# A change to a kernel

A Trainium2 kernel in raw Bass. Each change is traced through the code before it is run; then its result is given, and at the end why.

## The inputs

From the reference program:

~~~python
kernel_name = 'mk_conv_seq_d1_conv_nchw512_a3f8e4'
_drawn_inputs = setup_inputs
def setup_inputs(seed: int = 0):
    np.random.seed(seed)
    _w = jnp.asarray
    def _rec_inputs():
        import jax
        import jax.numpy as jnp
        _gk = jax.random.key(seed)
        x = -9.26e-05 + 0.9999 * jax.random.normal(jax.random.fold_in(_gk, 1), (8, 512, 96, 96), jnp.float32)
        return x
    x = _rec_inputs()
    def _L0_conv_setup():
        import jax, jax.numpy as jnp
        import numpy as np
        NEG_INF = -jnp.inf
        key = jax.random.key(seed)
        ks = jax.random.split(key, 8)
        B, C, H, W = (8, 512, 96, 96)
        IC = max(1, C // 8)
        s = 1.0 / np.sqrt(C)
        x = jax.random.normal(ks[0], (B, C, H, W), dtype=jnp.float32)
        Wq = jax.random.normal(ks[1], (IC, C), dtype=jnp.float32) * s
        bq = jax.random.normal(ks[2], (IC,), dtype=jnp.float32) * s
        Wk = jax.random.normal(ks[3], (IC, C), dtype=jnp.float32) * s
        bk = jax.random.normal(ks[4], (IC,), dtype=jnp.float32) * s
        Wv = jax.random.normal(ks[5], (C, C), dtype=jnp.float32) * s
        bv = jax.random.normal(ks[6], (C,), dtype=jnp.float32) * s
        gamma = jnp.full((1,), 0.5, dtype=jnp.float32)
        return {'x': x, 'Wq': Wq, 'bq': bq, 'Wk': Wk, 'bk': bk, 'Wv': Wv, 'bv': bv, 'gamma': gamma}
    _L0_conv_all = _L0_conv_setup()
    _L0_conv_in = {k: v for k, v in _L0_conv_all.items() if k in ('Wq', 'bq', 'Wk', 'bk', 'Wv', 'bv', 'gamma', )}
    del _L0_conv_all
    return {
        "x": x,
        "L0_conv_Wq": _L0_conv_in["Wq"],
        "L0_conv_bq": _L0_conv_in["bq"],
        "L0_conv_Wk": _L0_conv_in["Wk"],
        "L0_conv_bk": _L0_conv_in["bk"],
        "L0_conv_Wv": _L0_conv_in["Wv"],
        "L0_conv_bv": _L0_conv_in["bv"],
        "L0_conv_gamma": _L0_conv_in["gamma"],
    }
def setup_inputs(seed=0):
    import zlib
    import numpy as np
    out = dict(_drawn_inputs(seed))
    spreads = {}
    factors = {'L0_conv_bk': 8.0, 'L0_conv_bv': 2.693}
    for name, (base, spread) in spreads.items():
        noise = np.random.default_rng([zlib.crc32(name.encode()), seed]).standard_normal(out[name].shape)
        drawn = base * np.exp(spread * noise) if base else spread * noise
        out[name] = jnp.asarray(drawn.astype(out[name].dtype))
    for name, factor in factors.items():
        out[name] = (out[name] * factor).astype(out[name].dtype)
    return out
~~~

## The kernel

This version passes the check below.

~~~python
from contextlib import ExitStack
import numpy as np
import concourse.bass as bass
from concourse import mybir
F32 = mybir.dt.float32
F32R = mybir.dt.float32r
ALU = mybir.AluOpType
ACT = mybir.ActivationFunctionType
AX_X = mybir.AxisListType.X
P = 128
MASKED = -3.0e38
BANK = 512
def build_program(nc, x, wkq_t, bias_kq, wv_t, bv, gamma, ident, diag, out):
    B, C, H, W = x.shape
    kq_kept_out = nc.dram_tensor("keys_queries", (B, P, H * W), F32).ap()
    values = nc.dram_tensor("values", (B, C // P, H * W, P), F32).ap()
    cross_attention(nc, x, wkq_t, bias_kq, wv_t, bv, gamma, ident, diag, kq_kept_out, values, out)
def cross_attention(nc, x, wkq_t, bias_kq, wv_t, bv_d, gamma_d, ident_d, diag_d, keys_queries, values, out):
    B, C, H, W = x.shape
    KT = C // P
    CT = C // P
    IC = wkq_t.shape[1] // 2
    BP = 2 * P
    NB = H * W // BP
    R = 4
    RW = R * W
    NG = H // R
    CH = 2 * R
    NCH = H // CH
    NU = H // R
    UNITS = CT * 2 * NU
    SLOTS = 12
    HALF = SLOTS // 2
    SPLIT = 8
    AHEAD = SLOTS - 1
    EXP_FIRST, EXP_LAST = 1, 7
    NORM_FIRST = 9
    PASS_FIRST = 12
    PER_CT = (NB - PASS_FIRST) // CT
    GAP = 2 * NU // PER_CT
    HELD = NB - PER_CT
    YR = 2 * R
    NY = H // YR
    KQ_PIECES = 10
    assert H == W and NB * BP == H * W and UNITS % SLOTS == 0 and PASS_FIRST + PER_CT * CT == NB
    assert 6 * RW <= (HALF - 1) * R * P and 3 * KT * BP == HALF * R * P and CT % 2 == 0 and NCH == 12 and NG % 2 == 0 and HELD % KQ_PIECES == 0
    with ExitStack() as ctx:
        def sb(name, shape, dt=F32):
            return ctx.enter_context(nc.sbuf_tensor(name, shape, dt))
        def sem(name):
            return ctx.enter_context(nc.semaphore(name))
        e_row = sb("e_row", [W, H, W])
        e_col = sb("e_col", [H, W, H])
        sums_of = [sb(f"sums{p}", [P, H, W]) for p in range(2)]
        w_hi = sb("w_hi", [P, KT, C], F32R)
        w_lo = sb("w_lo", [P, KT, C], F32R)
        kq_hi = sb("kq_hi", [P, KT, 2 * IC], F32R)
        kq_lo = sb("kq_lo", [P, KT, 2 * IC], F32R)
        ring_a = sb("ring_a", [P, SPLIT * R * P])
        ring_b = sb("ring_b", [P, (SLOTS - SPLIT) * R * P], F32R)
        def block_of(part, at):
            return part[:, at * R * P:at * R * P + KT * BP].rearrange("p (t n) -> p t n", t=KT)
        x_in = [sb("x_in", [P, KT, BP])[:, :, :], block_of(ring_a, HALF)]
        x_hi = [sb("x_hi", [P, KT, BP], F32R)[:, :, :], block_of(ring_b, 0)]
        x_lo = [sb("x_lo", [P, KT, BP], F32R)[:, :, :], block_of(ring_b, (SLOTS - SPLIT) // 2)]
        kq_out = sb("kq_out", [2 * IC, BP])
        v_out = [sb(f"v_out{t}", [P, C]) for t in range(2)]
        max_row = sb("max_row", [W, H])
        max_col = sb("max_col", [H, W])
        sum_row = sb("sum_row", [W, H])
        sum_col = sb("sum_col", [H, W])
        ident = sb("ident", [P, P])
        diag = sb("diag", [H, H])
        bkq = sb("bkq", [P, 1])
        bv = sb("bv", [P, CT])
        gamma = sb("gamma", [P, 1])
        gamma_bv = sb("gamma_bv", [P, CT])
        stage = ring_a
        def ring(s):
            if s < SPLIT:
                part = ring_a[0:H, s * R * P:(s + 1) * R * P]
            else:
                part = ring_b[0:H, (s - SPLIT) * R * P:(s - SPLIT + 1) * R * P].bitcast(F32)
            return part.rearrange("p (r c) -> p r c", r=R)
        def k_rows(p):
            return stage[:, p * RW:(p + 1) * RW]
        def k_cols(p):
            return stage[:, (2 + p) * RW:(3 + p) * RW]
        def q_cols(p):
            return stage[:, (4 + p) * RW:(5 + p) * RW]
        def sum_of(b, ct):
            return sums_of[(b + ct) % 2]
        def kq_of(b):
            return sums_of[(b + 1) % 2]
        def flat(t):
            return t[:, :, :].rearrange("p h w -> p (h w)")
        raw = flat(sum_of(0, 0))
        wv_raw = raw[:, 0:KT * C].rearrange("p (t o) -> p t o", t=KT)
        wkq_raw = raw[:, KT * C:KT * (C + 2 * IC)].rearrange("p (t o) -> p t o", t=KT)
        ps = ctx.enter_context(nc.psum_tensor("ps", [P, 8, BANK], F32))
        V_BANK, KQ_BANK, ROW_BANK, COL_BANK = 0, 2, 4, 6
        params_in = sem("params_in")
        wv_scaled = sem("wv_scaled")
        hi_split = sem("hi_split")
        lo_split = sem("lo_split")
        bias_scaled = sem("bias_scaled")
        x_loaded = [sem(f"x_loaded{p}") for p in range(2)]
        x_hi_done = sem("x_hi_done")
        x_lo_done = sem("x_lo_done")
        v_mm = [sem(f"v_mm{t}") for t in range(2)]
        v_kept = [sem(f"v_kept{t}") for t in range(2)]
        v_stored = [sem(f"v_stored{t}") for t in range(2)]
        kq_mm = sem("kq_mm")
        kq_kept = sem("kq_kept")
        kq_stored = sem("kq_stored")
        kq_loaded = sem("kq_loaded")
        zeros_laid = sem("zeros_laid")
        k_rows_laid = sem("k_rows_laid")
        k_cols_laid = [sem(f"k_cols_laid{p}") for p in range(2)]
        q_cols_laid = sem("q_cols_laid")
        e_row_mm = sem("e_row_mm")
        e_col_mm = sem("e_col_mm")
        e_row_kept = sem("e_row_kept")
        e_col_kept = sem("e_col_kept")
        max_done = sem("max_done")
        stat_turned = sem("stat_turned")
        joint_done = sem("joint_done")
        shifted = sem("shifted")
        exp_done = sem("exp_done")
        sum_done = sem("sum_done")
        total_done = sem("total_done")
        inv_done = sem("inv_done")
        scaled_row = sem("scaled_row")
        scaled_col = sem("scaled_col")
        p_row_turned = [sem(f"p_row_turned{p}") for p in range(2)]
        p_col_turned = [sem(f"p_col_turned{p}") for p in range(2)]
        p_row_kept = [sem(f"p_row_kept{p}") for p in range(2)]
        p_col_kept = [sem(f"p_col_kept{p}") for p in range(2)]
        v_in = [sem(f"v_in{s}") for s in range(SLOTS)]
        att_mm = sem("att_mm")
        att_kept = sem("att_kept")
        y_loaded = [sem(f"y_loaded{p}") for p in range(2)]
        out_stored = [sem(f"out_stored{r}") for r in range(NY)]
        def chunk_of(e, c):
            return e[:, c * CH:(c + 1) * CH, :]
        def blocks_before(k):
            i, rest = divmod(k - GAP // 2, GAP)
            return [PASS_FIRST + i] if rest == 0 and 0 <= i < NB - PASS_FIRST else []
        def slot(n):
            b, i = divmod(n, NB)
            return n % 2 if b == 0 or i < PASS_FIRST else 0
        had, has_next, uses = {}, {}, {}
        for p in range(2):
            those = [n for n in range(B * NB) if slot(n) == p]
            for j, n in enumerate(those):
                had[n] = those[j - 1] if j else -1
                has_next[n] = those[j + 1] if j + 1 < len(those) else None
                uses[n] = j + 1
        def held(n):
            b, i = divmod(n, NB)
            return max(b - 1, 0) * HELD + (min(i + 1, HELD) if b else 0)
        block_ = ctx.enter_context(nc.Block())
        @block_.sync
        def _(sp):
            def load_x(n):
                b, i = divmod(n, NB)
                sp.wait_ge(x_hi_done, had[n] + 1)
                sp.wait_ge(x_lo_done, had[n] + 1)
                if i == 1 and b:
                    sp.wait_ge(att_mm, (b - 1) * UNITS)
                sp.dma_start(x_in[slot(n)],
                             x[b].rearrange("(t p) h w -> p t (h w)", p=P)[:, :, i * BP:(i + 1) * BP]
                             ).then_inc(x_loaded[slot(n)], 16)
            def load_next_x(n):
                behind = has_next[n]
                if behind is not None and (behind < NB or behind % NB != 1):
                    load_x(behind)
            def store_values(n):
                b, i = divmod(n, NB)
                for t in range(2):
                    sp.wait_ge(v_kept[t], n + 1)
                    sp.dma_start(values[b].rearrange("t n c -> n t c")[i * BP + t * P:i * BP + (t + 1) * P, :, :],
                                 v_out[t][:, :].rearrange("p (t c) -> p t c", t=CT)).then_inc(v_stored[t], 16)
            def store_kq(n):
                b, i = divmod(n, NB)
                if b and i < HELD:
                    sp.wait_ge(kq_kept, n + 1)
                    sp.dma_start(keys_queries[b, :, i * BP:(i + 1) * BP], kq_out[:, :]).then_inc(kq_stored, 16)
            def landed(b, ct, r):
                sp.wait_ge(out_stored[r], (b * CT + ct + 1) * 16)
            def load_kq(b, j):
                if j == 0:
                    for r in range(NY):
                        landed(b - 1, CT - 2, r)
                    sp.wait_ge(kq_stored, b * HELD * 16)
                some = slice(j * (HELD // KQ_PIECES) * BP, (j + 1) * (HELD // KQ_PIECES) * BP)
                sp.dma_start(flat(kq_of(b))[:, some], keys_queries[b, :, some]).then_inc(kq_loaded, 16)
            def load_values(m):
                b, k = divmod(m, UNITS)
                ct, u = divmod(k, 2 * NU)
                rows, u = divmod(u, NU)
                s = m % SLOTS
                if m >= SLOTS:
                    sp.wait_ge(att_mm, m - SLOTS + 1)
                v = values[b, ct].rearrange("(h w) c -> h w c", w=W)
                if rows:
                    src = v[u * R:(u + 1) * R, :, :].rearrange("r w c -> w r c")
                else:
                    src = v[:, u * R:(u + 1) * R, :]
                sp.dma_start(ring(s), src).then_inc(v_in[s], 16)
            def load_y(b, ct, r):
                sp.dma_start(sum_of(b, ct)[:, r * YR:(r + 1) * YR, :],
                             x[b, ct * P:(ct + 1) * P, r * YR:(r + 1) * YR, :]
                             ).then_inc(y_loaded[(b + ct) % 2], 16)
            def store_y(b, ct, r):
                sp.wait_ge(att_kept, b * UNITS + ct * 2 * NU + NU + (r + 1) * (YR // R))
                sp.dma_start(out[b, ct * P:(ct + 1) * P, r * YR:(r + 1) * YR, :],
                             sum_of(b, ct)[:, r * YR:(r + 1) * YR, :]).then_inc(out_stored[r], 16)
            sp.dma_start(wv_raw, wv_t.rearrange("(t p) o -> p t o", p=P)).then_inc(params_in, 16)
            sp.dma_start(wkq_raw, wkq_t.rearrange("(t p) o -> p t o", p=P)).then_inc(params_in, 16)
            sp.dma_start(gamma[:, :], gamma_d).then_inc(params_in, 16)
            sp.dma_start(bkq[:, :], bias_kq).then_inc(params_in, 16)
            sp.dma_start(bv[:, :], bv_d).then_inc(params_in, 16)
            sp.dma_start(ident[:, :], ident_d).then_inc(params_in, 16)
            sp.dma_start(diag[:, :], diag_d).then_inc(params_in, 16)
            load_x(0)
            load_x(1)
            for n in range(NB):
                load_next_x(n)
                store_values(n)
                if n == 2:
                    sp.wait_ge(lo_split, 2)
                    for r in range(NY):
                        load_y(0, 0, r)
            for b in range(B):
                more = b + 1 < B
                next_n = (b + 1) * NB
                first = b * UNITS
                def block(i):
                    if more:
                        load_next_x(next_n + i)
                        store_values(next_n + i)
                        store_kq(next_n + i)
                if more:
                    load_x(next_n + 1)
                if b:
                    for r in range(NY):
                        landed(b - 1, CT - 1, r)
                        load_y(b, 0, r)
                block(0)
                for t in range(2):
                    sp.wait_ge(v_stored[t], (b + 1) * NB * 16)
                sp.wait_ge(e_row_mm, (b + 1) * NG)
                sp.wait_ge(e_col_mm, (b + 1) * NG)
                for m in range(HALF):
                    load_values(first + m)
                for i in range(1, PASS_FIRST):
                    block(i)
                    for r in range(2 * i - 2, min(2 * i, NY)):
                        load_y(b, 1, r)
                if more:
                    sp.wait_ge(v_mm[1], next_n + PASS_FIRST)
                    sp.wait_ge(kq_mm, next_n + PASS_FIRST)
                for m in range(HALF, AHEAD):
                    load_values(first + m)
                for k in range(UNITS):
                    ct, u = divmod(k, 2 * NU)
                    rows, u = divmod(u, NU)
                    if more:
                        for i in blocks_before(k):
                            load_next_x(next_n + i)
                    if k + AHEAD < UNITS:
                        load_values(first + k + AHEAD)
                    r, rest = divmod(u, YR // R)
                    if rest == 0 and rows and r:
                        store_y(b, ct, r - 1)
                    if rest == 0 and not rows and ct and r == 0:
                        store_y(b, ct - 1, NY - 1)
                    if rest == 1 and not rows and 0 < ct < CT - 1:
                        landed(b, ct - 1, r)
                        load_y(b, ct + 1, r)
                    if rest == 1 and not rows and more and ct == CT - 1 and 0 < r <= KQ_PIECES:
                        load_kq(b + 1, r - 1)
                    if more:
                        for i in blocks_before(k - 2):
                            store_values(next_n + i)
                            store_kq(next_n + i)
                store_y(b, CT - 1, NY - 1)
            for r in range(NY):
                landed(B - 1, CT - 1, r)
            for t in range(2):
                sp.wait_ge(v_stored[t], B * NB * 16)
        @block_.tensor
        def _(pe):
            pe.wait_ge(params_in, 7 * 16)
            pe.wait_ge(hi_split, 2)
            pe.wait_ge(lo_split, 2)
            def block(n):
                p = slot(n)
                pe.wait_ge(x_hi_done, n + 1)
                pe.wait_ge(x_lo_done, n + 1)
                for t in range(2):
                    at = slice(t * P, (t + 1) * P)
                    pe.wait_ge(v_kept[t], n)
                    i = 0
                    for k in range(KT):
                        for v, w in ((x_hi, w_hi), (x_hi, w_lo), (x_lo, w_hi)):
                            mm = nc.tensor.matmul(ps[:, V_BANK + t, 0:C], v[p][:, k, at], w[:, k, :],
                                                  start=(i == 0), stop=(i == 3 * KT - 1))
                            i += 1
                    mm.then_inc(v_mm[t], 1)
                pe.wait_ge(kq_kept, max(n - 1, 0))
                i = 0
                for k in range(KT):
                    for w, v in ((kq_hi, x_hi), (kq_hi, x_lo), (kq_lo, x_hi)):
                        mm = nc.tensor.matmul(ps[:, KQ_BANK + n % 2, 0:BP], w[:, k, :], v[p][:, k, :],
                                              start=(i == 0), stop=(i == 3 * KT - 1))
                        i += 1
                mm.then_inc(kq_mm, 1)
            def energies(b):
                pe.wait_ge(att_kept, b * UNITS)
                pe.wait_ge(kq_kept, (b + 1) * NB)
                if b:
                    pe.wait_ge(kq_loaded, b * KQ_PIECES * 16)
                kq = kq_of(b)
                for g in range(NG):
                    p, at = g % 2, b * NG + g
                    pe.wait_ge(k_rows_laid, at + 1)
                    pe.wait_ge(e_row_kept, max(at - 1, 0))
                    for r in range(R):
                        mm = nc.tensor.matmul(ps[0:W, ROW_BANK + p, r * W:(r + 1) * W], kq[:, g * R + r, :],
                                              k_rows(p)[:, r * W:(r + 1) * W], start=True, stop=True)
                    mm.then_inc(e_row_mm, 1)
                    pe.wait_ge(k_cols_laid[p], at // 2 + 1)
                    pe.wait_ge(q_cols_laid, at + 1)
                    pe.wait_ge(e_col_kept, max(at - 1, 0))
                    for r in range(R):
                        mm = nc.tensor.matmul(ps[0:H, COL_BANK + p, r * H:(r + 1) * H],
                                              q_cols(p)[:, r * H:(r + 1) * H],
                                              k_cols(p)[:, r * H:(r + 1) * H], start=True, stop=True)
                    mm.then_inc(e_col_mm, 1)
            def turn_stats(row, col):
                nc.tensor.transpose(ps[0:H, ROW_BANK, 0:W], row[:, :], ident[0:W, 0:W]).then_inc(stat_turned, 1)
                nc.tensor.transpose(ps[0:W, COL_BANK, 0:H], col[:, :], ident[0:H, 0:H]).then_inc(stat_turned, 1)
            def turn_probs(b, c):
                at = b * NCH + c
                pe.wait_ge(scaled_row, at + 1)
                for p in range(2):
                    pe.wait_ge(p_row_kept[p], at)
                    for r in range(R):
                        mm = nc.tensor.transpose(ps[0:W, ROW_BANK + p, r * W:(r + 1) * W],
                                                 e_row[:, c * CH + p * R + r, :], ident[0:W, 0:W])
                    mm.then_inc(p_row_turned[p], 1)
                pe.wait_ge(scaled_col, at + 1)
                for p in range(2):
                    pe.wait_ge(p_col_kept[p], at)
                    for r in range(R):
                        mm = nc.tensor.transpose(ps[0:H, COL_BANK + p, r * H:(r + 1) * H],
                                                 e_col[:, c * CH + p * R + r, :], ident[0:H, 0:H])
                    mm.then_inc(p_col_turned[p], 1)
            def attend(m, rows, u):
                s, bank = m % SLOTS, ROW_BANK + m % 4
                a = e_row if rows else e_col
                pe.wait_ge(v_in[s], (m // SLOTS + 1) * 16)
                pe.wait_ge(att_kept, max(m - 3, 0))
                for r in range(R):
                    mm = nc.tensor.matmul(ps[:, bank, r * W:(r + 1) * W], ring(s)[:, r, :],
                                          a[:, u * R + r, :], start=True, stop=True)
                mm.then_inc(att_mm, 1)
            for n in range(NB):
                block(n)
            for b in range(B):
                def beside(i):
                    if b + 1 < B:
                        block((b + 1) * NB + i)
                energies(b)
                beside(0)
                pe.wait_ge(max_done, (b + 1) * NG * 2)
                turn_stats(max_row, max_col)
                for i in range(EXP_FIRST, EXP_LAST + 1):
                    beside(i)
                pe.wait_ge(sum_done, (b + 1) * NCH * 2)
                turn_stats(sum_row, sum_col)
                beside(EXP_LAST + 1)
                for c in range(NCH):
                    turn_probs(b, c)
                    if c % 4 == 3:
                        beside(NORM_FIRST + c // 4)
                for p in range(2):
                    pe.wait_ge(p_row_kept[p], (b + 1) * NCH)
                    pe.wait_ge(p_col_kept[p], (b + 1) * NCH)
                for k in range(UNITS):
                    ct, u = divmod(k, 2 * NU)
                    rows, u = divmod(u, NU)
                    for i in blocks_before(k):
                        beside(i)
                    attend(b * UNITS + k, rows, u)
        @block_.scalar
        def _(act):
            act.wait_ge(params_in, 7 * 16)
            nc.scalar.activation(kq_hi[:, :, :], wkq_raw, ACT.Copy).then_inc(hi_split, 1)
            act.wait_ge(wv_scaled, 1)
            nc.scalar.activation(w_hi[:, :, :], wv_raw, ACT.Copy).then_inc(hi_split, 1)
            def split(n):
                p = slot(n)
                act.wait_ge(x_loaded[p], uses[n] * 16)
                act.wait_ge(v_mm[1], had[n] + 1)
                act.wait_ge(kq_mm, had[n] + 1)
                nc.scalar.activation(x_hi[p], x_in[p], ACT.Copy).then_inc(x_hi_done, 1)
            def block(n):
                b, i = divmod(n, NB)
                more = n + 1 < B * NB
                if more and slot(n + 1) != slot(n):
                    split(n + 1)
                act.wait_ge(v_mm[0], n + 1)
                act.wait_ge(v_stored[0], n * 16)
                nc.scalar.activation(v_out[0][:, :], ps[:, V_BANK, 0:C], ACT.Copy).then_inc(v_kept[0], 1)
                act.wait_ge(kq_mm, n + 1)
                if b and i < HELD:
                    kq = kq_out[:, :]
                    act.wait_ge(kq_stored, held(n - 1) * 16)
                else:
                    kq = flat(kq_of(b))[:, i * BP:(i + 1) * BP]
                    if b and i == HELD:
                        for r in range(NY):
                            act.wait_ge(out_stored[r], ((b - 1) * CT + CT - 1) * 16)
                nc.scalar.activation(kq, ps[:, KQ_BANK + n % 2, 0:BP],
                                     ACT.Identity, bias=bkq[:, 0:1], scale=1.0).then_inc(kq_kept, 1)
                if more and slot(n + 1) == slot(n):
                    split(n + 1)
            def lay_keys(b, g):
                p, at = g % 2, b * NG + g
                act.wait_ge(e_row_mm, max(at - 1, 0))
                nc.scalar.activation(k_rows(p)[IC:2 * IC, :],
                                     flat(kq_of(b))[0:IC, g * RW:(g + 1) * RW], ACT.Copy).then_inc(k_rows_laid, 1)
                if p == 0:
                    act.wait_ge(e_col_mm, max(at - 1, 0))
                    nc.scalar.activation(k_cols(0)[IC:2 * IC, :].rearrange("c (r h) -> c r h", r=R),
                                         kq_of(b)[0:IC, :, g * R:(g + 1) * R].rearrange("c h r -> c r h"),
                                         ACT.Copy).then_inc(k_cols_laid[0], 1)
            def energies(b):
                act.wait_ge(kq_kept, (b + 1) * NB)
                if b:
                    act.wait_ge(kq_loaded, b * KQ_PIECES * 16)
                act.wait_ge(zeros_laid, b + 1)
                lay_keys(b, 0)
                act.wait_ge(att_mm, b * UNITS)
                for g in range(NG):
                    if g + 1 < NG:
                        lay_keys(b, g + 1)
                    act.wait_ge(e_row_mm, b * NG + g + 1)
                    nc.scalar.activation(e_row[:, g * R:(g + 1) * R, :].rearrange("w h v -> w (h v)"),
                                         ps[0:W, ROW_BANK + g % 2, 0:RW], ACT.Copy).then_inc(e_row_kept, 1)
            def exps(b, c):
                for j, e in enumerate((e_row, e_col)):
                    act.wait_ge(shifted, (b * NCH + c) * 2 + j + 1)
                    nc.scalar.activation(chunk_of(e, c), chunk_of(e, c), ACT.Exp).then_inc(exp_done, 1)
            def keep_rows(b, c):
                for p in range(2):
                    act.wait_ge(p_row_turned[p], b * NCH + c + 1)
                    at = c * CH + p * R
                    nc.scalar.activation(e_row[:, at:at + R, :].rearrange("v h w -> v (h w)"),
                                         ps[0:W, ROW_BANK + p, 0:RW], ACT.Copy).then_inc(p_row_kept[p], 1)
            split(0)
            for n in range(NB):
                block(n)
            for b in range(B):
                def beside(i):
                    if b + 1 < B:
                        block((b + 1) * NB + i)
                energies(b)
                beside(0)
                c = 0
                for i in range(EXP_FIRST, EXP_LAST + 1):
                    beside(i)
                    while c * (EXP_LAST - EXP_FIRST + 1) < NCH * (i - EXP_FIRST + 1):
                        exps(b, c)
                        c += 1
                beside(EXP_LAST + 1)
                for c in range(NCH):
                    keep_rows(b, c)
                    if c % 4 == 3:
                        beside(NORM_FIRST + c // 4)
                for i in range(PASS_FIRST, NB):
                    beside(i)
        @block_.vector
        def _(dve):
            dve.wait_ge(params_in, 7 * 16)
            nc.vector.tensor_scalar(wv_raw, wv_raw, gamma[:, 0:1], None, ALU.mult).then_inc(wv_scaled, 1)
            nc.vector.tensor_scalar(gamma_bv[:, :], bv[:, :], gamma[:, 0:1], None,
                                    ALU.mult).then_inc(bias_scaled, 1)
            dve.wait_ge(hi_split, 1)
            nc.vector.tensor_tensor(kq_lo[:, :, :], wkq_raw, kq_hi[:, :, :].bitcast(F32),
                                    ALU.subtract).then_inc(lo_split, 1)
            dve.wait_ge(wv_scaled, 1)
            dve.wait_ge(hi_split, 2)
            nc.vector.tensor_tensor(w_lo[:, :, :], wv_raw, w_hi[:, :, :].bitcast(F32),
                                    ALU.subtract).then_inc(lo_split, 1)
            dve.wait_ge(bias_scaled, 1)
            def split(n):
                p = slot(n)
                dve.wait_ge(x_hi_done, n + 1)
                dve.wait_ge(v_mm[1], had[n] + 1)
                dve.wait_ge(kq_mm, had[n] + 1)
                nc.vector.tensor_tensor(x_lo[p], x_in[p], x_hi[p].bitcast(F32),
                                        ALU.subtract).then_inc(x_lo_done, 1)
            def block(n):
                if n + 1 < B * NB and slot(n + 1) != slot(n):
                    split(n + 1)
                dve.wait_ge(v_mm[1], n + 1)
                dve.wait_ge(v_stored[1], n * 16)
                nc.vector.tensor_copy(v_out[1][:, :], ps[:, V_BANK + 1, 0:C]).then_inc(v_kept[1], 1)
            def energies(b):
                dve.wait_ge(att_mm, b * UNITS)
                for g in range(NG):
                    at = b * NG + g
                    lines = slice(g * R, (g + 1) * R)
                    dve.wait_ge(e_col_mm, at + 1)
                    nc.vector.tensor_tensor(
                        e_col[:, lines, :], ps[0:H, COL_BANK + g % 2, 0:RW].rearrange("h (w g) -> h w g", w=R),
                        diag[:, :].unsqueeze(1).to_broadcast([H, R, H]), ALU.add).then_inc(e_col_kept, 1)
                    dve.wait_ge(e_row_kept, at + 1)
                    nc.vector.tensor_reduce(max_row[:, lines], e_row[:, lines, :], AX_X,
                                            ALU.max).then_inc(max_done, 1)
                    dve.wait_ge(e_col_kept, at + 1)
                    nc.vector.tensor_reduce(max_col[:, lines], e_col[:, lines, :], AX_X,
                                            ALU.max).then_inc(max_done, 1)
            def join_maxima(b):
                dve.wait_ge(stat_turned, b * 4 + 2)
                nc.vector.tensor_tensor(max_col[:, :], ps[0:H, ROW_BANK, 0:W], max_col[:, :],
                                        ALU.max).then_inc(joint_done, 1)
                nc.vector.tensor_tensor(max_row[:, :], ps[0:W, COL_BANK, 0:H], max_row[:, :],
                                        ALU.max).then_inc(joint_done, 1)
            def sums(b, c):
                for j, (e, total) in enumerate(((e_row, sum_row), (e_col, sum_col))):
                    dve.wait_ge(exp_done, (b * NCH + c) * 2 + j + 1)
                    nc.vector.tensor_reduce(total[:, c * CH:(c + 1) * CH], chunk_of(e, c), AX_X,
                                            ALU.add).then_inc(sum_done, 1)
            def join_sums(b):
                dve.wait_ge(stat_turned, b * 4 + 4)
                nc.vector.tensor_tensor(sum_col[:, :], ps[0:H, ROW_BANK, 0:W], sum_col[:, :],
                                        ALU.add).then_inc(total_done, 1)
                nc.vector.tensor_tensor(sum_row[:, :], ps[0:W, COL_BANK, 0:H], sum_row[:, :],
                                        ALU.add).then_inc(total_done, 1)
                dve.wait_ge(total_done, b * 2 + 2)
                nc.vector.reciprocal(sum_row[:, :], sum_row[:, :]).then_inc(inv_done, 1)
                nc.vector.reciprocal(sum_col[:, :], sum_col[:, :]).then_inc(inv_done, 1)
                dve.wait_ge(inv_done, b * 2 + 2)
            def scale_cols(c):
                nc.vector.tensor_tensor(chunk_of(e_col, c), chunk_of(e_col, c),
                                        sum_col[:, c * CH:(c + 1) * CH].unsqueeze(2).to_broadcast([H, CH, H]),
                                        ALU.mult).then_inc(scaled_col, 1)
            def keep_cols(b, c):
                for p in range(2):
                    dve.wait_ge(p_col_turned[p], b * NCH + c + 1)
                    at = c * CH + p * R
                    nc.vector.tensor_copy(e_col[:, at:at + R, :].rearrange("g w h -> g (w h)"),
                                          ps[0:H, COL_BANK + p, 0:RW]).then_inc(p_col_kept[p], 1)
            def keep_unit(b, m, ct, rows, u):
                into = sum_of(b, ct)
                got = ps[:, ROW_BANK + m % 4, 0:RW]
                dve.wait_ge(att_mm, m + 1)
                if rows:
                    part = into[:, u * R:(u + 1) * R, :].rearrange("p h w -> p (h w)")
                    nc.vector.tensor_tensor(part, got, part, ALU.add).then_inc(att_kept, 1)
                else:
                    part = into[:, :, u * R:(u + 1) * R]
                    nc.vector.scalar_tensor_tensor(part, got.rearrange("p (r h) -> p h r", r=R),
                                                   gamma_bv[:, ct:ct + 1], part, ALU.add,
                                                   ALU.add).then_inc(att_kept, 1)
            split(0)
            for n in range(NB):
                block(n)
            for b in range(B):
                def beside(i):
                    if b + 1 < B:
                        block((b + 1) * NB + i)
                energies(b)
                beside(0)
                join_maxima(b)
                c = 0
                for i in range(EXP_FIRST, EXP_LAST + 1):
                    beside(i)
                    while c * (EXP_LAST - EXP_FIRST + 1) < NCH * (i - EXP_FIRST + 1):
                        sums(b, c)
                        c += 1
                join_sums(b)
                scale_cols(0)
                beside(EXP_LAST + 1)
                for c in range(NCH):
                    if c + 1 < NCH:
                        scale_cols(c + 1)
                    keep_cols(b, c)
                    if c % 4 == 3:
                        beside(NORM_FIRST + c // 4)
                for k in range(UNITS):
                    ct, u = divmod(k, 2 * NU)
                    rows, u = divmod(u, NU)
                    for i in blocks_before(k):
                        beside(i)
                    if u == 0 and rows:
                        dve.wait_ge(att_kept, b * UNITS + k)
                    elif u == 0:
                        dve.wait_ge(y_loaded[(b + ct) % 2], (b * CT // 2 + ct // 2 + 1) * NY * 16)
                    keep_unit(b, b * UNITS + k, ct, rows, u)
                    for i in blocks_before(k - 1):
                        n = (b + 1) * NB + i
                        if n + 1 < B * NB and slot(n + 1) == slot(n):
                            split(n + 1)
        @block_.gpsimd
        def _(pool):
            for b in range(B):
                if b:
                    pool.wait_ge(att_mm, b * UNITS - SLOTS + HALF - 1)
                nc.gpsimd.memset(stage[0:IC, 0:4 * RW], 0.0).then_inc(zeros_laid, 1)
                pool.wait_ge(kq_kept, (b + 1) * NB)
                if b:
                    pool.wait_ge(kq_loaded, b * KQ_PIECES * 16)
                pool.wait_ge(zeros_laid, b + 1)
                for g in range(NG):
                    p = g % 2
                    some = slice(g * R, (g + 1) * R)
                    pool.wait_ge(e_col_mm, max(b * NG + g - 1, 0))
                    nc.gpsimd.tensor_copy(q_cols(p).rearrange("c (r h) -> c r h", r=R),
                                          kq_of(b)[:, :, some].rearrange("c h r -> c r h")).then_inc(q_cols_laid, 1)
                    if p:
                        pool.wait_ge(q_cols_laid, b * NG + g + 1)
                        nc.gpsimd.tensor_copy(k_cols(1)[IC:2 * IC, :].rearrange("c (r h) -> c r h", r=R),
                                              kq_of(b)[0:IC, :, some].rearrange("c h r -> c r h")
                                              ).then_inc(k_cols_laid[1], 1)
                        pool.wait_ge(k_cols_laid[1], (b * NG + g) // 2 + 1)
                pool.wait_ge(joint_done, (b + 1) * 2)
                for c in range(NCH):
                    for e, top in ((e_row, max_row), (e_col, max_col)):
                        nc.gpsimd.tensor_tensor(
                            chunk_of(e, c), chunk_of(e, c),
                            top[:, c * CH:(c + 1) * CH].unsqueeze(2).to_broadcast([H, CH, H]),
                            ALU.subtract).then_inc(shifted, 1)
                pool.wait_ge(inv_done, (b + 1) * 2)
                for c in range(NCH):
                    nc.gpsimd.tensor_tensor(
                        chunk_of(e_row, c), chunk_of(e_row, c),
                        sum_row[:, c * CH:(c + 1) * CH].unsqueeze(2).to_broadcast([W, CH, W]),
                        ALU.mult).then_inc(scaled_row, 1)
def kernel(x, L0_conv_Wq, L0_conv_bq, L0_conv_Wk, L0_conv_bk, L0_conv_Wv, L0_conv_bv, L0_conv_gamma):
    import concourse.bacc as bacc
    from concourse.bass_utils import run_bass_kernel_spmd
    x = np.ascontiguousarray(x)
    wq, wk, wv = np.asarray(L0_conv_Wq), np.asarray(L0_conv_Wk), np.asarray(L0_conv_Wv)
    side = x.shape[2]
    arrays = {
        "x": x,
        "wkq_t": np.ascontiguousarray(np.concatenate([wk, wq]).T),
        "bias_kq": np.concatenate([np.asarray(L0_conv_bk), np.asarray(L0_conv_bq)]).reshape(P, 1),
        "wv_t": np.ascontiguousarray(wv.T),
        "bv": np.ascontiguousarray(np.asarray(L0_conv_bv).reshape(-1, P).T),
        "gamma": np.ascontiguousarray(np.tile(np.asarray(L0_conv_gamma), P).reshape(P, 1)),
        "ident": np.eye(P, dtype=np.float32),
        "diag": np.where(np.eye(side, dtype=bool), np.float32(MASKED), np.float32(0)).astype(np.float32),
    }
    nc = bacc.Bacc("TRN2", target_bir_lowering=False, num_devices=1)
    args = [nc.dram_tensor(f"{n}_dram", a.shape, F32, kind="ExternalInput").ap() for n, a in arrays.items()]
    out = nc.dram_tensor("out_dram", x.shape, F32, kind="ExternalOutput").ap()
    build_program(nc, *args, out)
    r = run_bass_kernel_spmd(nc, [{f"{n}_dram": a for n, a in arrays.items()}], core_ids=[0])
    return r.results[0]["out_dram"]
~~~

## The check

Each version is built for the chip and then run in the instruction-level simulator with its race detector on. The run must end, and the outputs must be finite and agree with the reference within bounds. A version can fail by a data race, a semaphore race, a deadlock, NaN or inf, wrong values, a read of memory that it has not written, or a refusal by the build. The simulator fills memory that was never written with NaN and refuses most reads of bytes that still belong to an earlier tile.

## Change 1, to the kernel above

~~~diff
--- before.py
+++ after.py
@@ -267,7 +267,7 @@
                     ct, u = divmod(k, 2 * NU)
                     rows, u = divmod(u, NU)
                     if more:
-                        for i in blocks_before(k):
+                        for i in blocks_before(k + 2):
                             load_next_x(next_n + i)
                     if k + AHEAD < UNITS:
                         load_values(first + k + AHEAD)
@@ -603,7 +603,7 @@
                     elif u == 0:
                         dve.wait_ge(y_loaded[(b + ct) % 2], (b * CT // 2 + ct // 2 + 1) * NY * 16)
                     keep_unit(b, b * UNITS + k, ct, rows, u)
-                    for i in blocks_before(k - 1):
+                    for i in blocks_before(k - 3):
                         n = (b + 1) * NB + i
                         if n + 1 < B * NB and slot(n + 1) == slot(n):
                             split(n + 1)
~~~

### Trace

1. The hunks.
   - Sync, unit loop: `blocks_before(k)` becomes `blocks_before(k + 2)` around `load_next_x`. It touches `x_in[0]`, `x_loaded[0]`, and the waits on `x_hi_done` and `x_lo_done`.
   - Vector, unit loop: `blocks_before(k - 1)` becomes `blocks_before(k - 3)` around `split(n + 1)`. It touches `x_lo[0]`, reads `x_in[0]` and `x_hi[0]`, and increments `x_lo_done`.

2. Constants: H = W = 96, NB = 36, NU = 24, UNITS = 192, PER_CT = 6, GAP = 8, HELD = 30. `blocks_before(k)` is nonempty at k = 4, 12, ..., 188, giving i = 12..35. Loads move from k = 4, 12, ..., 188 to 2, 10, ..., 186. Vector splits move from 5, 13, ..., 189 to 7, 15, ..., 191.

3. Is any trip lost at an end? The first load index is 2, which is not negative. The last split falls at k = 191, and `range(UNITS)` ends at 191. All 24 calls survive on both engines, so the order of n in `x_lo_done` and `x_loaded` is unchanged.

4. Can the earlier load overwrite `x_in[0]` while it is being read? At k = 2, i = 12 loads block 13 (numbers relative to next_n). `load_x` waits `x_hi_done` and `x_lo_done` at `had[n] + 1`, which is the split of block 12. Both splitters count in order of n, so that value proves that both readers of block 12 have finished. At k = 10 block 14 is loaded behind the split of 13 in the same way. `load_x` keeps its waits wherever it is called, so the overwrite is ordered.

5. Can sync now block on a split that needs something sync issues later? At k = 2, block 12 was split in `block(11)`, because slots 11 and 12 differ; that lies before the units. At k = 10, sync needs the vector split of 13, placed after `keep_unit` of unit 7. Unit 7 needs values 0..7, while sync has already issued values through 9 + 11 = 20. The scalar split of 13 ends `block(12)`; it needs block 13 loaded (issued at k = 2), `v_mm[1]` and `kq_mm` from tensor at k = 4, `v_stored[0]` for block 11, and earlier `kq_stored`. All were issued before k = 10.

6. Tensor runs block 13 before unit 12 and needs `x_lo_done`. The vector split comes after unit 7. Tensor units 8..11 wait `att_kept` at most m - 3, reaching count 8 within the batch. The split after unit 7 waits on block 12's matmuls, already ahead of unit 4 in tensor's queue. No cycle appears.

7. Middle trip at the kq switch, i = 30, k = 148. Scalar waits `out_stored` for ct = 2. The last `store_y(b, 2, NY-1)` is issued at k = 144. Sync's load at 146 needs the split of 30, at the end of block 29; the load at 154 needs the split of 31, which follows block 30 on scalar. The required stores precede that load, and the stores of block 29 values and kq occur at k = 142. This order holds.

8. Column-to-row and ct boundaries: the split after unit 47 precedes the `y_loaded` wait at 48, and the y loads for ct + 1 are issued by local u = 23. The split after unit 23 precedes the `att_kept` wait at 24. Neither depends on a later sync command in a circle.

9. Last trip: sync at k = 186 waits for the split of 35, after unit 183, then loads block 0 of the following batch into slot 0. Tensor and vector handle block 35 at 188; vector splits the following block after unit 191, before `energies(b + 1)`. The scalar split ends block 35. Sync at 190 stores block 35, needing `v_kept[1]` from vector at 188, which is before that split. For b = 6, `has_next` is None and `n + 1 < B * NB` is false at n = 287.

10. Could scalar overwrite `x_hi[0]` while the delayed vector split still reads it? Scalar's split of 14 waits `v_mm[1]` and `kq_mm` for block 13, and tensor's block 13 waits `x_lo_done` for 13. That increment follows the vector read. Vector's write to `x_lo[0]` keeps its own two matmul waits, and the neighbouring `keep_unit` calls touch only sums, PSUM and `gamma_bv`.

11. Could two loads in flight confuse `x_loaded[0]`? The Trainium skill's DMA page warns that two transfers sharing a semaphore can fill each other's count. Here the next load waits on `x_hi_done` of the previous block, and scalar reached that only after the full `uses[n] * 16`. One load per slot is in flight.

12. The riskiest access is the earlier write of `x_in[0]`, closed by `sp.wait_ge(x_lo_done, had[n] + 1)` with its `x_hi_done` partner. The tightest count, k = 191, still fits. Arithmetic and operands are unchanged. The forecast is a pass.

Verdict before the run: it passes the check (chance of passing: 95 in 100).

### Result

The version passed the check. It also gave the right result on a Trainium2 chip.

## Why change 1 passed

A near version deadlocked:

~~~text
DeadlockException: Deadlock detected!
simulate(): machine quiescent with 6 timeline(s) still parked — deadlock:
  Core 0: DVE waits for PE, PE waits for DVE.
  Core 0: DVE is stuck at I-39130 (EventSemaphore, just before kernel.py:512): v_mm1 (Sem110) is 84 and must be >= 85. PE I-13041 (Matmult, kernel.py:308) would add 1, but comes 24 instructions after I-13016, where PE is stuck; 203 more instructions would add to it.
[cut]
~~~

From that version to this one:

~~~diff
--- before.py
+++ after.py
@@ -268,5 +268,5 @@
                     rows, u = divmod(u, NU)
                     if more:
-                        for i in blocks_before(k):
+                        for i in blocks_before(k + 2):
                             load_next_x(next_n + i)
                     if k + AHEAD < UNITS:
@@ -604,5 +604,5 @@
                         dve.wait_ge(y_loaded[(b + ct) % 2], (b * CT // 2 + ct // 2 + 1) * NY * 16)
                     keep_unit(b, b * UNITS + k, ct, rows, u)
-                    for i in blocks_before(k - 5):
+                    for i in blocks_before(k - 3):
                         n = (b + 1) * NB + i
                         if n + 1 < B * NB and slot(n + 1) == slot(n):
~~~

The easiest place to break was the last vector split of each batch. `blocks_before(k)` answers at k = 4, 12, ..., 188, so `blocks_before(k - 3)` answers at 7, ..., 191. The loop `for k in range(UNITS)` ends at 191, so all 24 calls remain.

With `k - 5` the last one falls at 193 and is lost. For b = 0 that is n = 71, so `split(72)` never runs and `x_lo_done` stays one short. `block(n)` on Vector splits one block ahead while slots alternate, so the shortage is hidden through block 83. Split 84 then brings the count to 84. At block 84 (slots of 84 and 85 equal) no split comes first: Vector waits at `dve.wait_ge(v_mm[1], n + 1)` for 85, and Tensor likely at `pe.wait_ge(x_lo_done, n + 1)` for 85. The message shows `v_mm1` at 84, and PE's adding instruction stands 24 after the stall, which matches two groups of 12 matmuls. The rule, from the code, is that every block needs one split.

The earlier load is ordered by `sp.wait_ge(x_hi_done, had[n] + 1)` and `sp.wait_ge(x_lo_done, had[n] + 1)`. At k = 10 it needs the split issued after unit 7.

The trace in hindsight. The forecast was right. Step 3 decided it: "the last split falls at k = 191, and `range(UNITS)` ends at 191". That is the limit the near version passed. Steps 4, 5 and 9 close the load's overwrite and the waits around it.

Step 8 is false in "the y loads for ct + 1 are issued by local u = 23". For the wait at 48, `0 < ct < CT - 1` excludes ct = 0. The ct = 1 loads come before the units, from `for r in range(2 * i - 2, min(2 * i, NY))`. The step's conclusion stands.

The pass settles the doubts about cycles in steps 5 to 9 for the simulator, and the chip run gave the right result as well.

To carry over. When work in an unrolled loop is delayed by an index offset, compute its last trigger against the loop's end. If one falls outside, follow the shared counter on, since work done one block ahead can hide the missing increment until much later.
